# A change to a kernel

A Trainium2 kernel in Tile for eight cores. Each change is traced through the code before it is run; then its result is given, and at the end why.

## The inputs

From the reference program:

~~~python
kernel_name = 'mk_prb_d2_jaxref_r8_7000af'
~~~

The reference program's inputs, by name, type and shape, before any split over the cores:

~~~text
L0_attn_x: bfloat16 [16, 256, 128]
L0_attn_A_log: bfloat16 [128, 16]
L0_attn_D_param: bfloat16 [128]
L0_attn_W_bc: bfloat16 [128, 32]
L0_attn_W_dt: bfloat16 [128, 64]
L0_attn_W_dtproj: bfloat16 [64, 128]
L0_attn_b_dtproj: bfloat16 [128]
L0_ffn_gate_w: bfloat16 [8, 128]
L0_ffn_w1: bfloat16 [8, 128, 512]
L0_ffn_b1: bfloat16 [8, 512]
L0_ffn_w2: bfloat16 [8, 512, 128]
L0_ffn_b2: bfloat16 [8, 128]
L1_attn_W_Q: bfloat16 [128, 128]
L1_attn_W_K: bfloat16 [128, 128]
L1_attn_W_V: bfloat16 [128, 128]
L1_ffn_gamma: bfloat16 [128]
L1_ffn_beta: bfloat16 [128]
L1_ffn_Wg: bfloat16 [8, 128]
L1_ffn_bg: bfloat16 [8]
L1_ffn_W1: bfloat16 [8, 512, 128]
L1_ffn_b1: bfloat16 [8, 512]
L1_ffn_W2: bfloat16 [8, 128, 512]
L1_ffn_b2: bfloat16 [8, 128]
~~~

## The kernel

This version passes the check below.

~~~python
import numpy as np
import ml_dtypes
import concourse.bass as bass
from concourse import mybir
from concourse.libnrt import PhysicalAddress
from concourse.replica_groups import get_dma_mask_from_physical, logical_to_physical_core_id
AF = mybir.ActivationFunctionType
OP = mybir.AluOpType
AX = mybir.AxisListType
F32 = mybir.dt.float32
BF = mybir.dt.bfloat16
E, FO, TT = 8, 4, 4
EPS = 1e-5
NPE = 2
def input_shard_spec():
    return {"L0_attn_x": (("core_a", "core_b", "hbm"), None, None)}
def _constants():
    ident = np.eye(128, dtype=np.float32)
    blocksum = np.zeros((128, 128), np.float32)
    for p in range(128):
        blocksum[p, p // 16 * 16:p // 16 * 16 + 16] = 1.0
    rsum = np.zeros((128, 8), np.float32)
    for p in range(128):
        rsum[p, p // 16] = 1.0
    idb = np.zeros((128, 16, 16), np.float32)
    for p in range(128):
        for j in range(16):
            if j % 8 == p // 16:
                idb[p, p % 16, j] = 1.0
    sel = np.zeros((128, NPE + 1, 128), np.float32)
    sel[:, NPE] = np.eye(128, dtype=np.float32) - 1.0 / 128.0
    for g in range(NPE):
        for m in range(128):
            sel[8 * g + m // 16, g, m] = 1.0
    a = np.concatenate([ident, blocksum, rsum, idb.reshape(128, 256)], axis=1).astype(ml_dtypes.bfloat16)
    return a, sel.reshape(128, (NPE + 1) * 128).astype(ml_dtypes.bfloat16)
def kernel(tc, ins, outs):
    nc = tc.nc
    PSUM = bass.MemoryType.PSUM
    S, SP = nc.scalar, nc.sync
    ET = mybir.EngineType
    x_in = ins["L0_attn_x"]
    out = outs[0]
    ca, cs = _constants()
    cst_d = nc.inline_tensor(ca, name="own_consts")
    sel_d = nc.inline_tensor(cs, name="own_sel")
    ncst = ca.shape[1]
    with (
        tc.tile_pool(name="sb", bufs=1) as sb,
        tc.tile_pool(name="wk", bufs=2) as wk,
        tc.tile_pool(name="pm", bufs=1, space=PSUM) as pm,
        tc.tile_pool(name="px", bufs=1, space=PSUM) as px,
        tc.tile_pool(name="pacc", bufs=1, space=PSUM) as pacc,
    ):
        def T(shape, dt=F32, name=None):
            return sb.tile(shape, dt, name=name)
        o_sb = T([128, TT * 128], BF, "o_sb")
        with tc.manual_schedule(engines={ET.PE, ET.Activation, ET.DVE, ET.Pool}):
            _layers(tc, ins, x_in, cst_d, sel_d, ncst, T, wk, pm, px, pacc, o_sb)
        every = T([128, 8, TT * 128], BF, "every")
        of = out[:, :, :].rearrange("b l d -> (b l) d").rearrange("(r p t) d -> p r (t d)", r=8, t=TT)
        with tc.collective(replica_groups=[list(range(8))], shared_outs=[every[:]], sems=7) as cc:
            for arm in tc.SwitchCoreId([ET.Pool, ET.SP, ET.Activation], n=128):
                base = arm.logical - arm.logical % 8
                rank = arm.logical % 8
                root = logical_to_physical_core_id(base, arm.node_id_4)
                groups = ((1,), (2,), (4,), (5,), (3,), (6,), (7,))
                if rank:
                    recv = cc.sems[[rank in g for g in groups].index(True)]
                    pa = PhysicalAddress.from_phys(root, node_id=arm.node_id_4)
                    cc.remote_dma(every[:, rank], o_sb[:], remote_sem=recv, pid=pa.pnc, routing_id=pa.rid,
                                  dma_engine_mask=get_dma_mask_from_physical(int(arm) % 128, root))
                else:
                    cc.wait_entry_barrier(synchronizes=[every[:]])
                    SP.dma_start(out=of[:, 0], in_=o_sb[:])
                    for n, (g, recv) in enumerate(zip(groups, cc.sems)):
                        total = 0
                        for r in g:
                            src = logical_to_physical_core_id(base + r, arm.node_id_4)
                            total += bin(get_dma_mask_from_physical(src, root)).count("1")
                        own = every[:, g[0]:g[-1] + 1]
                        cc.wait_inc(recv, total, acquire=[own])
                        (S if n % 2 else SP).dma_start(out=of[:, g[0]:g[-1] + 1], in_=own)
def _layers(tc, ins, x_in, cst_d, sel_d, ncst, T, wk, pm, px, pacc, o_sb):
    nc = tc.nc
    PSUM = bass.MemoryType.PSUM
    V, S, G, PE, SP = nc.vector, nc.scalar, nc.gpsimd, nc.tensor, nc.sync
    fl = lambda a: a.rearrange("p t d -> p (t d)")
    x_sb = T([128, TT, 128], BF, "x_sb")
    SP.dma_start(out=x_sb[:], in_=x_in[:, :, :].rearrange("b l d -> (b l) d").rearrange("(p t) d -> p t d", t=TT))
    cst = T([128, ncst], BF, "cst")
    S.dma_start(out=cst[:], in_=cst_d[:, :])
    wdt = T([128, 64], BF, "wdt")
    SP.dma_start(out=wdt[:], in_=ins["L0_attn_W_dt"][:, :])
    wdtp = T([64, 128], BF, "wdtp")
    S.dma_start(out=wdtp[:], in_=ins["L0_attn_W_dtproj"][:, :])
    alog = T([128, 16], BF, "alog")
    SP.dma_start(out=alog[:], in_=ins["L0_attn_A_log"][:, :])
    brow = T([1, 128], BF, "brow")
    SP.dma_start(out=brow[:], in_=ins["L0_attn_b_dtproj"][:].unsqueeze(0))
    wbc = T([128, 32], BF, "wbc")
    SP.dma_start(out=wbc[:], in_=ins["L0_attn_W_bc"][:, :])
    sel = T([128, (NPE + 1) * 128], BF, "sel")
    SP.dma_start(out=sel[:], in_=sel_d[:, :])
    rows = T([19, 128], BF, "rows")
    SP.dma_start(out=rows[0:8, :], in_=ins["L0_ffn_gate_w"][:, :])
    SP.dma_start(out=rows[8:16, :], in_=ins["L1_ffn_Wg"][:, :])
    SP.dma_start(out=rows[16:17, :], in_=ins["L0_attn_D_param"][:].unsqueeze(0))
    SP.dma_start(out=rows[17:18, :], in_=ins["L1_ffn_gamma"][:].unsqueeze(0))
    SP.dma_start(out=rows[18:19, :], in_=ins["L1_ffn_beta"][:].unsqueeze(0))
    b1r = T([16, 512], BF, "b1r")
    SP.dma_start(out=b1r[0:8, :], in_=ins["L0_ffn_b1"][:, :])
    SP.dma_start(out=b1r[8:16, :], in_=ins["L1_ffn_b1"][:, :])
    b2a = T([128, 128], BF, "b2a")
    b2b = T([128, 128], BF, "b2b")
    wbp = T([128, TT, 128], BF, "wbp")
    for z in (b2a, b2b, wbp):
        G.memset(z[:], 0.0)
    SP.dma_start(out=b2a[0:8, :], in_=ins["L0_ffn_b2"][:, :])
    bgr = T([1, 8], BF, "bgr")
    SP.dma_start(out=bgr[:], in_=ins["L1_ffn_bg"][:].unsqueeze(0))
    cg = T([128, 2, 8], F32, "cg")
    w1a = [T([128, 2, 512], BF, f"w1a{i}") for i in range(4)]
    w2a = [T([128, 2, FO, 128], BF, f"w2a{i}") for i in range(4)]
    def load_w0(i):
        SP.dma_start(out=w1a[i][:], in_=ins["L0_ffn_w1"][2 * i:2 * i + 2].rearrange("e p f -> p e f"))
        SP.dma_start(out=w2a[i][:], in_=ins["L0_ffn_w2"][2 * i:2 * i + 2].rearrange("e (p o) d -> p e o d", o=FO))
    load_w0(0)
    ident = cst[:, 0:128]
    blocksum = cst[:, 128:256]
    rsum = cst[:, 256:264]
    idb = cst[:, 264:520].rearrange("p (h j) -> p h j", j=16)
    S.preload_act_table_set("natural_log_exp_and_others")
    ones = T([128, 128], BF, "ones")
    eps = T([128, 2], F32, "eps")
    V.memset(eps[:, 0:1], EPS)
    V.memset(eps[:, 1:2], EPS * EPS)
    V.memset(ones[:], 1.0)
    abar = T([128, 16, 2, 256], F32, "abar")
    V.memset(abar[:].rearrange("p g b l -> p (g b) l")[:, :, 0:1], 0.0)
    st = T([128, TT, 6], F32, "st")
    mv = T([128, TT, 2], F32, "mv")
    for t in range(TT):
        V.bn_stats(st[:, t, :], x_sb[:, t, :])
    for t in range(TT):
        V.bn_aggr(mv[:, t, :], st[:, t, :])
    lnv = T([128, TT], F32, "lnv")
    rstd = T([128, TT], F32, "rstd")
    nmr = T([128, TT], F32, "nmr")
    pad = pacc.tile([128, 128], F32, name="pad", tag="acc")
    def fill(n):
        for _ in range(n):
            PE.matmul(pad[:], lhsT=ones[:], rhs=ones[:], start=True, stop=True)
    fill(22)
    with (
        tc.tile_pool(name="pA", bufs=2, space=PSUM) as pA,
        tc.tile_pool(name="pA1", bufs=1, space=PSUM) as pA1,
    ):
        wdtT_ps = pA1.tile([64, 128], BF, name="wdtT_ps", tag="x")
        PE.transpose(wdtT_ps[:], wdt[:], ident)
        wdtT = T([64, 128], BF, "wdtT")
        S.copy(wdtT[:], wdtT_ps[:])
        S.activation(lnv[:], mv[:, :, 1], AF.Ln, bias=eps[:, 0:1])
        S.activation(rstd[:], lnv[:], AF.Exp, scale=-0.5)
        V.scalar_tensor_tensor(nmr[:], mv[:, :, 0], -1.0, rstd[:], OP.mult, OP.mult)
        xh = T([128, TT, 128], BF, "xh")
        for t in range(TT):
            if t < 3:
                V.tensor_scalar(xh[:, t, :], x_sb[:, t, :], mv[:, t, 0:1], rstd[:, t:t + 1], OP.subtract, OP.mult)
            else:
                S.activation(xh[:, t, :], x_sb[:, t, :], AF.Identity, bias=nmr[:, t:t + 1], scale=rstd[:, t:t + 1])
        xrT_ps = px.tile([128, TT, 128], BF, name="xrT_ps", tag="acx")
        for t in range(TT):
            PE.transpose(xrT_ps[:, t, :], x_sb[:, t, :], ident)
        wc_ps = pA1.tile([128, 128], F32, name="wc_ps", tag="x")
        PE.matmul(wc_ps[:], lhsT=wdtT[:], rhs=wdtp[:], start=True, stop=True)
        wc = T([128, 128], BF, "wc")
        S.copy(wc[:], wc_ps[:])
        expA = T([128, 16], F32, "expA")
        S.activation(expA[:], alog[:], AF.Exp)
        xrT = T([128, TT, 128], BF, "xrT")
        V.tensor_copy(xrT[:], xrT_ps[:])
        xhT_ps = pm.tile([128, TT, 128], BF, name="xhT_ps", tag="m")
        fill(8)
        for t in range(TT):
            PE.transpose(xhT_ps[:, t, :], xh[:, t, :], ident)
        bdt_ps = pA1.tile([128, 1], F32, name="bdt_ps", tag="x")
        PE.matmul(bdt_ps[:], lhsT=brow[:], rhs=ones[0:1, 0:1], start=True, stop=True)
        bdt = T([128, 1], F32, "bdt")
        V.tensor_copy(bdt[:], bdt_ps[:])
        xTn = T([128, 128, TT], BF, "xTn")
        for h in (slice(0, 64), slice(64, 128)):
            S.copy(xTn[:, h, :], xhT_ps[:].rearrange("d t p -> d p t")[:, h, :])
        xTnf = xTn[:].rearrange("d p t -> d (p t)")
        wbr = T([128, 2, 8, 16], BF, "wbr")
        selA = T([128, 128, 16], BF, "selA")
        def mk_selA(q):
            G.tensor_tensor(
                selA[:, 32 * q:32 * q + 32, :],
                ident[:, 32 * q:32 * q + 32].unsqueeze(2).to_broadcast([128, 32, 16]),
                expA[:].unsqueeze(1).to_broadcast([128, 32, 16]),
                OP.mult,
            )
        mk_selA(0)
        G.tensor_copy(wbr[:], wbc[:].rearrange("p (c n) -> p c n", c=2).unsqueeze(2).to_broadcast([128, 2, 8, 16]))
        for q in range(1, 4):
            mk_selA(q)
        selA2 = selA[:].rearrange("p d n -> p (d n)")
        z_ps = [pA.tile([128, 256], F32, name="z_ps", tag="a") for j in range(2)]
        zc = T([128, 512], F32, "zc")
        lz = T([128, 512], F32, "lz")
        delta = T([128, 512], BF, "delta")
        u = T([128, 512], BF, "u")
        hf = [slice(0, 256), slice(256, 512)]
        fill(6)
        rz = T([128, 512], F32, "rz")
        xT = T([128, TT, 128], BF, "xT")
        V.tensor_copy(xT[:], xhT_ps[:])
        for j in range(2):
            PE.matmul(z_ps[j][:], lhsT=wc[:], rhs=xTnf[:, hf[j]], start=True, stop=True)
        for j in range(2):
            S.activation(zc[:, hf[j]], z_ps[j][:], AF.Abs, bias=bdt[:])
            V.tensor_scalar(rz[:, hf[j]], z_ps[j][:], bdt[:], 0.0, OP.add, OP.max)
        fill(6)
        bc_ps = [px.tile([128, 512], F32, name="bc_ps0", tag="acx"), pm.tile([128, 512], F32, name="bc_ps1", tag="m")]
        for c in range(2):
            PE.matmul(bc_ps[c][:], lhsT=wbr[:, c].rearrange("p a n -> p (a n)"), rhs=xTnf, start=True, stop=True)
        fill(4)
        prep_ps = pacc.tile([128, 160], BF, name="prep_ps", tag="acc")
        rowsT_ps = prep_ps[:, 128:147]
        b1T_ps = prep_ps[:, 0:128].rearrange("p (a b) -> p a b", b=16)
        PE.transpose(rowsT_ps, rows[:], ident[:19, :19])
        for fo in range(FO):
            PE.transpose(b1T_ps[:, fo, :], b1r[:].rearrange("e (p o) -> e o p", o=FO)[:, fo, :], ident[:16, :16])
            PE.transpose(b1T_ps[:, FO + fo, :], b1r[:, fo * 128:(fo + 1) * 128], ident[:16, :16])
        for j in range(2):
            S.activation(zc[:, hf[j]], zc[:, hf[j]], AF.Exp, scale=-1.0)
        for j in range(2):
            S.activation(lz[:, hf[j]], zc[:, hf[j]], AF.Ln, bias=1.0)
        cols = T([128, 19], F32, "cols")
        b1T = T([128, 2 * FO, 16], F32, "b1T")
        wgT, dpar, gam, bet = cols[:, 8:16], cols[:, 16:17], cols[:, 17:18], cols[:, 18:19]
        bcr = T([128, 2, 512], BF, "bcr")
        S.copy(bcr[:, 0, :], bc_ps[0][:])
        for j in range(2):
            V.tensor_tensor(delta[:, hf[j]], rz[:, hf[j]], lz[:, hf[j]], OP.add)
        for j in range(2):
            V.tensor_tensor(u[:, hf[j]], delta[:, hf[j]], xTnf[:, hf[j]], OP.mult)
        V.tensor_copy(cols[:], rowsT_ps)
        V.tensor_copy(b1T[:], b1T_ps)
        gwT = T([128, 8], BF, "gwT")
        G.tensor_copy(gwT[:], cols[:, 0:8])
        diagD = T([128, 128], BF, "diagD")
        G.tensor_tensor(diagD[:], ident, dpar.to_broadcast([128, 128]), OP.mult)
        wgg = T([128, 8], F32, "wgg")
        wgh = T([128, 8], BF, "wgh")
        wgl = T([128, 8], BF, "wgl")
        wgb = T([128, 8], BF, "wgb")
        betr = T([128, 128], BF, "betr")
        G.tensor_tensor(wgg[:], wgT, gam.to_broadcast([128, 8]), OP.mult)
        G.tensor_copy(wgh[:], wgg[:])
        G.tensor_tensor(wgl[:], wgg[:], wgh[:], OP.subtract)
        G.tensor_copy(wgb[:], wgT)
        G.tensor_copy(betr[:], bet.to_broadcast([128, 128]))
        u_rep = T([128, 16, 512], BF, "u_rep")
        wqkv = T([128, 3, 128], BF, "wqkv")
        for g in (2, 6, 3, 8, 4, 9, 5, 10, 7, 11, 12, 13, 14, 15):
            SP.dma_start(out=u_rep[:, g, :], in_=u[8 * g:8 * g + 8, :].unsqueeze(1).to_broadcast([8, 16, 512]))
            if g == 10:
                load_w0(1)
            if g == 11:
                for j, n in enumerate(("W_Q", "W_K", "W_V")):
                    SP.dma_start(out=wqkv[:, j, :], in_=ins["L1_attn_" + n][:, :])
        load_w0(2)
        load_w0(3)
        xTf = fl(xT[:])
        b8 = lambda a: a[:].unsqueeze(2).to_broadcast([128, TT, 8])
        POOL_BX = {0: 6, 1: 8, 3: 9, 5: 10, 6: 11, 7: 12, 8: 13, 9: 14, 10: 15}
        bxs = [wk.tile([128, 512], BF, name="bx", tag="bx", bufs=16) for g in range(16)]
        def decay(k):
            s_ps = pA.tile([128, 2, 512], F32, name="s_ps", tag="a")
            for j in range(2):
                g = 2 * k + j
                PE.matmul(s_ps[:, j, :], lhsT=selA2[:, g * 128:(g + 1) * 128], rhs=delta[:], start=True, stop=True)
            S.activation(
                abar[:, 2 * k:2 * k + 2].rearrange("p g b l -> p (g b) l")[:, :, 1:256],
                s_ps[:].rearrange("p g (b l) -> p (g b) l", b=2)[:, :, 1:256],
                AF.Exp, scale=-1.0,
            )
        def decay1(g):
            s_ps = pA.tile([128, 512], F32, name="s_ps", tag="a")
            PE.matmul(s_ps[:], lhsT=selA2[:, g * 128:(g + 1) * 128], rhs=delta[:], start=True, stop=True)
            S.activation(abar[:, g, :, 1:256], s_ps[:].rearrange("p (b l) -> p b l", b=2)[:, :, 1:256], AF.Exp, scale=-1.0)
        def up_(g):
            up = pA1.tile([128, 512], F32, name="up", tag="x")
            PE.matmul(up[:], lhsT=sel[:, g * 128:(g + 1) * 128], rhs=u[:], start=True, stop=True)
            V.tensor_tensor(bxs[g][:], up[:], bcr[:, 0, :], OP.mult)
        def bx_(g, eng):
            eng.tensor_tensor(bxs[g][:], u_rep[:, g, :], bcr[:, 0, :], OP.mult)
        hss = {}
        def scan(g):
            hss[g] = wk.tile([128, 512], BF, name="hs", tag="hs", bufs=6)
            V.tensor_tensor_scan(hss[g][:], abar[:, g].rearrange("p b l -> p (b l)"), bxs[g][:], 0.0, OP.mult, OP.add)
            if g not in (13, 15):
                hx_(g, G)
            if g in POOL_BX:
                bx_(POOL_BX[g], G)
        def hx_(g, eng):
            eng.tensor_tensor(bxs[g][:], hss[g][:], bcr[:, 1, :], OP.mult)
        def ymm(g):
            for t in range(TT):
                PE.matmul(acc[t][:, 8 * g:8 * g + 8], lhsT=bxs[g][:].rearrange("q (p t) -> q t p", t=TT)[:, t, :], rhs=rsum,
                          start=False, stop=False, skip_group_check=True)
        S.copy(bcr[:, 1, :], bc_ps[1][:])
        def router_a(lg, name, gap=lambda: None):
            m8 = T([128, TT, 8], F32, name + "m8")
            for t in range(TT):
                V.max(m8[:, t, :], lg[:, t, :])
            gap()
            ex = T([128, TT, 8], F32, name + "ex")
            V.tensor_tensor(ex[:], lg[:], m8[:, :, 0:1].to_broadcast([128, TT, 8]), OP.subtract)
            mk = T([128, TT, 8], F32, name + "mk")
            V.tensor_tensor(mk[:], lg[:], m8[:, :, 1:2].to_broadcast([128, TT, 8]), OP.is_ge)
            return ex, mk
        def router_b(ex, mk, w_out, epsk, name, gap=lambda: None):
            zs = T([128, TT], F32, name + "zs")
            V.tensor_reduce(zs[:], ex[:], AX.X, OP.add)
            V.tensor_tensor(mk[:], mk[:], ex[:], OP.mult)
            gap()
            ss = T([128, TT], F32, name + "ss")
            V.tensor_reduce(ss[:], mk[:], AX.X, OP.add)
            V.scalar_tensor_tensor(ss[:], zs[:], epsk, ss[:], OP.mult, OP.add)
            V.reciprocal(ss[:], ss[:])
            V.tensor_tensor(w_out[:], mk[:], b8(ss), OP.mult)
            V.tensor_copy(wbp[:, :, 0:8], w_out[:])
            return wbp
        T_wT = {}
        def bias2(wb, b2, name, copy, first=False):
            wT_ps = pm.tile([128, 512], F32, name=name + "wT_ps", tag="m")
            for t in range(TT):
                PE.matmul(wT_ps[:, t * 128:(t + 1) * 128], lhsT=wb[:, t, :], rhs=ident, start=True, stop=True)
            yield
            wT = T_wT[name] = T([128, 512], BF, name + "wT")
            copy(wT[:], wT_ps[:])
            yield
            for t in range(TT):
                PE.matmul(acc[t], lhsT=wT[:, t * 128:(t + 1) * 128], rhs=b2[:], start=first and t % 2 == 0, stop=False, skip_group_check=True)
            yield
        decay1(0)
        up_(0)
        decay1(1)
        decay(1)
        scan(0)
        up_(1)
        bx_(2, V)
        scan(1)
        decay(2)
        lg_ps = pm.tile([128, TT + 1, 8], F32, name="lg_ps", tag="m")
        for t in range(TT):
            PE.matmul(lg_ps[:, t, :], lhsT=xrT[:, t, :], rhs=gwT[:], start=True, stop=True)
        PE.matmul(lg_ps[:, TT, :], lhsT=ones[:], rhs=gwT[:], start=True, stop=True)
        lg0 = T([128, TT, 8], F32, "lg0")
        gs0 = T([128, TT, 8], F32, "gs0")
        V.tensor_tensor(lg0[:], lg_ps[:, 0:TT, :], b8(rstd), OP.mult)
        bx_(3, V)
        V.tensor_tensor(gs0[:], lg_ps[:, TT:TT + 1, :].to_broadcast([128, TT, 8]), b8(nmr), OP.mult)
        scan(2)
        V.tensor_tensor(lg0[:], lg0[:], gs0[:], OP.add)
        bx_(4, V)
        decay(3)
        ex0, mk0 = router_a(lg0, "r0")
        scan(3)
        bx_(5, V)
        scan(4)
        decay(4)
        decay(5)
        decay(6)
        decay(7)
        S.activation(ex0[:], ex0[:], AF.Exp)
        S.preload_act_table_set("gelu_and_others")
        scan(5)
        w0 = T([128, TT, 8], F32, "w0")
        ach = [pacc.tile([128, 2, 128], F32, name="acc0", tag="acc"), px.tile([128, 2, 128], F32, name="acc1", tag="acx")]
        acc = [ach[t // 2][:, t % 2, :] for t in range(TT)]
        H2 = (slice(0, 2), slice(2, 4))
        def add_acc(src, start=False, halves=(0, 1)):
            for h in halves:
                PE.matmul(fl(ach[h][:]), lhsT=ident, rhs=fl(src[:, H2[h]]), start=start, stop=False, skip_group_check=True)
        add_acc(x_sb, start=True)
        for t in range(TT):
            PE.matmul(acc[t], lhsT=xT[:, t, :], rhs=diagD[:], start=False, stop=False, skip_group_check=True)
        st0 = {}
    with (
        tc.tile_pool(name="ph", bufs=3, space=PSUM, reuse_waits="tile") as ph,
        tc.tile_pool(name="po", bufs=2, space=PSUM, reuse_waits="tile") as po,
    ):
        def moe(w1_of, w2_of, xin, bias_of, nm, done, close, step, scaled=None):
            hT, oes, last = {}, {}, None
            def hidden(i):
                e, fo = divmod(i, FO)
                pool, tag = (po, "oe") if i == 3 else (ph, "h")
                h_ps = pool.tile([128, 512], F32, name=nm + "h_ps", tag=tag)
                PE.matmul(h_ps[:], lhsT=w1_of(e, fo), rhs=xin, start=True, stop=True)
                hT[i] = wk.tile([128, 512], BF, name=nm + "hT", tag="hT", bufs=6)
                return S.activation(hT[i][:], h_ps[:], AF.Gelu, bias=bias_of(e, fo))
            for i in range(E * FO + 2):
                if i < E * FO and i != 3:
                    last = hidden(i)
                if i == 2:
                    hidden(3)
                if scaled and i >= (E - 1) * FO:
                    if i < E * FO:
                        scaled(i, hT[i])
                    if i - 2 >= (E - 1) * FO:
                        step(i)
                        continue
                if i >= 2:
                    e, fo = divmod(i - 2, FO)
                    tail = e == E - 1
                    if fo == 0:
                        oes[e] = po.tile([128, TT, 128], F32, name=nm + "oe", tag="oe")
                        part = [oes[e][:, t, :] for t in range(TT)]
                        if tail:
                            part[TT - 1] = pm.tile([128, 128], F32, name=nm + "oex", tag="m")[:]
                    for t in ((3, 0, 1, 2) if tail else range(TT)):
                        PE.matmul(part[t], lhsT=hT[i - 2][:, t * 128:(t + 1) * 128], rhs=w2_of(e, fo),
                                  start=(fo == 0 and (t in (0, 3) if tail else t == 0)), stop=(fo == FO - 1), skip_group_check=True)
                    if fo == FO - 1:
                        if tail:
                            close(part)
                        else:
                            done(e, oes[e])
                step(i)
            return last
        def weigh(oe, w, e):
            tmp = wk.tile([128, TT, 128], BF, name="tmp", tag="tmp", bufs=5)
            V.tensor_tensor(tmp[:], oe[:], w[:, :, e:e + 1].to_broadcast([128, TT, 128]), OP.mult)
            return tmp
        SP.dma_start(out=b2b[0:8, :], in_=ins["L1_ffn_b2"][:, :])
        w1b = [T([128, 1024], BF, f"w1b{i}") for i in range(4)]
        w2b = [T([128, FO, 256], BF, f"w2b{i}") for i in range(4)]
        w1f = ins["L1_ffn_W1"][:, :, :].rearrange("e f d -> (e f) d")
        w2f = ins["L1_ffn_W2"][:, :, :].rearrange("e d f -> (e d) f")
        for i in range(4):
            SP.dma_start_transpose(out=w1b[i][:].unsqueeze(1), in_=w1f[1024 * i:1024 * i + 1024, :])
            SP.dma_start_transpose(out=w2b[i][:], in_=w2f[256 * i:256 * i + 256, :])
        wTr = T([128, 3, 128], BF, "wTr")
        wT1 = T([128, 3, 128], BF, "wT1")
        tmps = {}
        x1 = T([128, TT, 128], F32, "x1")
        tmp3 = T([128, 128], F32, "tmp3")
        def done0(e, oe):
            tmps[e] = weigh(oe, w0, e)
        wB = u_rep[:, 2, :]
        h7 = {}
        def scaled0(i, h):
            h7[i] = h
            if i in (28, 29):
                n = 512 if i == 28 else 256
                G.tensor_tensor(h[:, 0:n], h[:, 0:n], wB[:, 0:n], OP.mult)
            else:
                V.tensor_tensor(h[:], h[:], wB, OP.mult)
        def last0(i, ts=range(TT)):
            for t in ts:
                PE.matmul(acc[t], lhsT=h7[i][:, t * 128:(t + 1) * 128], rhs=w2a[3][:, 1, i - 28, :],
                          start=False, stop=False, skip_group_check=True)
        def comb(e):
            add_acc(tmps[e])
        scans = {5: (7,), 6: (8,), 10: (9,), 13: (10,), 14: (11,), 17: (12,), 20: (13,), 22: (14,)}
        ymms = {3: (2, 3), 7: (4,), 11: (5, 6), 14: (7,), 20: (8,), 23: (9,), 26: (10,), 27: (13,)}
        def step0(i):
            if i == 0:
                st0["wb"] = router_b(ex0, mk0, w0, 1e-9, "r0", lambda: bx_(7, V))
                scan(6)
            for g in scans.get(i, ()):
                scan(g)
                if g == 13:
                    hx_(g, V)
            if i == 29:
                hx_(15, V)
            if i == 1:
                for g in (0, 1):
                    ymm(g)
                cg_ps = pm.tile([128, 2, 8], F32, name="cg_ps", tag="m")
                PE.matmul(cg_ps[:, 0, :], lhsT=betr[:], rhs=wgb[:], start=True, stop=False)
                PE.matmul(cg_ps[:, 0, :], lhsT=ones[0:1, :], rhs=bgr[:], start=False, stop=True)
                PE.matmul(cg_ps[:, 1, :], lhsT=ones[:], rhs=wgh[:], start=True, stop=False)
                PE.matmul(cg_ps[:, 1, :], lhsT=ones[:], rhs=wgl[:], start=False, stop=True)
                st0["cg"] = cg_ps
            if i == 4:
                S.copy(cg[:], st0["cg"][:])
            if i in ymms:
                for g in ymms[i]:
                    ymm(g)
            if i == 15:
                st0["b2"] = bias2(st0["wb"], b2a, "r0", S.copy)
                next(st0["b2"])
            if i in (16, 19):
                next(st0["b2"])
            if i == 16:
                SP.dma_start(out=wB, in_=T_wT["r0"][E - 1:E, :].unsqueeze(1).to_broadcast([1, 128, 512]))
            if i in (11, 19, 25):
                e = {11: 0, 19: 2, 25: 4}[i]
                V.tensor_tensor(tmps[e + 1][:], tmps[e][:], tmps[e + 1][:], OP.add)
            if i == 25:
                scan(15)
            if i in (18, 22):
                comb({18: 1, 22: 3}[i])
            if i == 30:
                ymm(11)
                ymm(12)
            if i == 31:
                comb(5)
                ymm(14)
                last0(28)
                comb(6)
                ymm(15)
                V.tensor_tensor(h7[29][:, 256:512], h7[29][:, 256:512], wB[:, 256:512], OP.mult)
                for ts in ((2, 3), (0, 1)):
                    for u_ in (30, 29, 31):
                        last0(u_, ts)
                S.preload_act_table_set("natural_log_exp_and_others")
            if i == 6:
                st0["qk"] = pm.tile([128, 3, 128], F32, name="qk_ps", tag="m")
                for j in range(3):
                    PE.matmul(st0["qk"][:, j, :], lhsT=wqkv[:, j, :], rhs=ident, start=True, stop=True)
            if i == 8:
                wT_ps = st0["qk"]
                S.copy(wTr[:], wT_ps[:])
            if i == 10:
                wc1 = st0["wc1"] = pm.tile([128, 3, 128], F32, name="wc1_ps", tag="m")
                PE.matmul(wc1[:].rearrange("p a c -> p (a c)"), lhsT=sel[:, NPE * 128:(NPE + 1) * 128],
                          rhs=wTr[:].rearrange("p a c -> p (a c)"), start=True, stop=True)
            if i == 12:
                wT_ps = st0["wc1"]
                S.copy(wT1[:, 0, :], wT_ps[:, 0, :])
                S.copy(wT1[:, 1:3, :].rearrange("p a (d h) -> p a d h", h=16), wT_ps[:, 1:3, :].rearrange("p a (h d) -> p a d h", d=8))
        moe(lambda e, fo: w1a[e // 2][:, e % 2, :].rearrange("p (f o) -> p o f", o=FO)[:, fo, :],
            lambda e, fo: w2a[e // 2][:, e % 2, fo, :],
            xTf, lambda e, fo: b1T[:, fo, e:e + 1], "m0", done0, None, step0, scaled0)
        def transposed(src, name, pool, tag, order=range(TT)):
            ps = pool.tile([128, 512], BF, name=name + "_ps", tag=tag)
            for t in order:
                PE.transpose(ps[:, t * 128:(t + 1) * 128], src[:, t, :], ident)
            return ps
        x1h = T([128, TT, 128], BF, "x1h")
        x1l = T([128, TT, 128], BF, "x1l")
        st2 = T([128, TT, 6], F32, "st2")
        mv2 = T([128, TT, 2], F32, "mv2")
        S.copy(x1h[:, 2:4, :], ach[1][:])
        S.copy(x1h[:, 0:2, :], ach[0][:])
        for t in (2, 3, 0, 1):
            V.bn_stats(st2[:, t, :], acc[t])
        for t in range(TT):
            V.bn_aggr(mv2[:, t, :], st2[:, t, :])
        ln2 = T([128, 2, TT], F32, "ln2")
        rs2 = T([128, TT], F32, "rs2")
        rs3 = T([128, TT], F32, "rs3")
        s2 = T([128, TT], F32, "s2")
        s3 = T([128, TT], F32, "s3")
        pad2 = po.tile([128, 128], F32, name="pad2", tag="oe")
        def fill2(n):
            for _ in range(n):
                PE.matmul(pad2[:], lhsT=ones[:], rhs=ones[:], start=True, stop=True, skip_group_check=True)
        fill2(3)
        x1hT = T([128, 512], BF, "x1hT")
        for h in (1, 0):
            ps = ph.tile([128, 256], BF, name="x1hT_ps", tag="h")
            for t in (0, 1):
                PE.transpose(ps[:, t * 128:(t + 1) * 128], x1h[:, 2 * h + t, :], ident)
            S.copy(x1hT[:, 256 * h:256 * h + 256], ps[:])
        fill2(8)
        S.copy(x1[:, 0:2, :], ach[0][:])
        S.copy(x1[:, 2:4, :], ach[1][:])
        G.tensor_tensor(x1l[:], x1[:], x1h[:], OP.subtract)
        S.activation(ln2[:, 1, :], mv2[:, :, 1], AF.Ln, bias=eps[:, 1:2], scale=1.0 + EPS)
        S.activation(rs3[:], ln2[:, 1, :], AF.Exp, scale=-0.5)
        S.activation(ln2[:, 0, :], mv2[:, :, 1], AF.Ln, bias=eps[:, 0:1])
        S.activation(rs2[:], ln2[:, 0, :], AF.Exp, scale=-0.5)
        xsh = T([128, TT, 128], BF, "xsh")
        r21 = T([128, TT], F32, "r21")
        xp3 = T([128, 128], F32, "xp3")
        lg1 = T([128, TT, 8], F32, "lg1")
        gs1 = T([128, TT, 8], F32, "gs1")
        w1_ = T([128, TT, 8], F32, "w1_")
        qhd = lambda a: a.rearrange("p t (h d) -> p (t h) d", d=8)
        kdh = lambda a: a.rearrange("p t (d h) -> p (t d) h", h=16)
        hd4 = lambda a: a.rearrange("p t (h d) -> p t h d", d=8)
        bq = lambda a: a[:].rearrange("p t h -> p (t h)").unsqueeze(2).to_broadcast([128, 64, 8])
        bk = lambda a: a[:].rearrange("p t d -> p (t d)").unsqueeze(2).to_broadcast([128, 32, 16])
        bt = lambda a: a[:].unsqueeze(2).to_broadcast([128, TT, 128])
        mq = T([128, TT, 16], F32, "mq")
        mk = T([128, TT, 8], F32, "mk")
        zq = T([128, TT, 16], F32, "zq")
        zk = T([128, TT, 8], F32, "zk")
        subq = T([128, TT, 128], F32, "subq")
        subk = T([128, TT, 128], F32, "subk")
        eq = T([128, TT, 128], BF, "eq")
        ek = T([128, TT, 128], BF, "ek")
        sq = T([128, TT, 128], BF, "sq")
        z4 = T([128, 64, 4], F32, "z4")
        z2 = T([128, 64, 2], F32, "z2")
        vt = T([128, TT, 128], BF, "vt")
        ao = T([128, TT, 128], BF, "ao")
        accS = T([128, TT, 128], F32, "accS")
        pre = T([128, TT, 128], F32, "pre")
        def qkv_mm(j, pool=pm, tag="m"):
            ps = pool.tile([128, TT, 128], F32, name="qk_ps", tag=tag)
            for t in range(TT):
                PE.matmul(ps[:, t, :], lhsT=x1hT[:, t * 128:(t + 1) * 128], rhs=wT1[:, j, :], start=True, stop=True)
            return ps
        def logits1():
            lg1_ps = pm.tile([128, TT, 8], F32, name="lg1_ps", tag="m")
            for t in range(TT):
                tk = slice(t * 128, (t + 1) * 128)
                PE.matmul(lg1_ps[:, t, :], lhsT=x1hT[:, tk], rhs=wgh[:], start=True, stop=False)
                PE.matmul(lg1_ps[:, t, :], lhsT=x1hT[:, tk], rhs=wgl[:], start=False, stop=False)
                PE.matmul(lg1_ps[:, t, :], lhsT=x1lT[:, tk], rhs=wgh[:], start=False, stop=True)
            V.tensor_tensor(gs1[:], cg[:, 1:2, :].to_broadcast([128, TT, 8]), b8(s3), OP.mult)
            V.tensor_reduce(zk[:].rearrange("p t d -> p (t d)"), kdh(ek[:]), AX.X, OP.add)
            V.tensor_tensor(gs1[:], gs1[:], cg[:, 0:1, :].to_broadcast([128, TT, 8]), OP.add)
            V.tensor_tensor(lg1[:], lg1_ps[:], b8(rs3), OP.mult)
            V.reciprocal(zk[:], zk[:])
            V.tensor_tensor(lg1[:], lg1[:], gs1[:], OP.add)
            V.reciprocal(zq[:], zq[:])
        xfT = T([128, 512], BF, "xfT")
        x1lT = T([128, 512], BF, "x1lT")
        q_ps = qkv_mm(0, ph, "h")
        k_ps = qkv_mm(1, ph, "h")
        x1lT_ps = transposed(x1l, "x1lT", po, "oe")
        v_ps = qkv_mm(2)
        V.tensor_reduce(mq[:].rearrange("p t h -> p (t h)"), qhd(q_ps[:]), AX.X, OP.max)
        V.scalar_tensor_tensor(s3[:], mv2[:, :, 0], -1.0, rs3[:], OP.mult, OP.mult)
        for t in (3, 2):
            G.tensor_tensor(xp3[:], x1[:, t, :], rs3[:, t:t + 1].to_broadcast([128, 128]), OP.mult)
            G.tensor_tensor(xsh[:, t, :], xp3[:], s3[:, t:t + 1].to_broadcast([128, 128]), OP.add)
        def xsh_(t):
            S.activation(xsh[:, t, :], x1[:, t, :], AF.Identity, bias=s3[:, t:t + 1], scale=rs3[:, t:t + 1])
        xsh_(0)
        for h in (slice(0, 2), slice(2, 4)):
            V.tensor_tensor(qhd(subq[:, h]), qhd(q_ps[:, h]), mq[:, h].rearrange("p t h -> p (t h)").unsqueeze(2).to_broadcast([128, 32, 8]), OP.subtract)
        V.tensor_reduce(mk[:].rearrange("p t d -> p (t d)"), kdh(k_ps[:]), AX.X, OP.max)
        fill2(6)
        for t in range(TT):
            S.activation(eq[:, t, :], subq[:, t, :], AF.Exp, scale=rs2[:, t:t + 1])
        xsh_(1)
        fill2(16)
        xsT_ps = transposed(xsh, "xsT", ph, "h")
        for h in (slice(0, 2), slice(2, 4)):
            V.tensor_tensor(kdh(subk[:, h]), kdh(k_ps[:, h]), mk[:, h].rearrange("p t d -> p (t d)").unsqueeze(2).to_broadcast([128, 16, 16]), OP.subtract)
        for t in range(TT):
            S.activation(ek[:, t, :], subk[:, t, :], AF.Exp, scale=rs2[:, t:t + 1])
        V.tensor_copy(vt[:], v_ps[:])
        V.tensor_copy(x1lT[:], x1lT_ps[:])
        V.tensor_scalar(xfT[:], xsT_ps[:], gam, bet, OP.mult, OP.add)
        G.tensor_tensor(z4[:], qhd(eq[:])[:, :, 0:4], qhd(eq[:])[:, :, 4:8], OP.add)
        G.tensor_tensor(z2[:], z4[:, :, 0:2], z4[:, :, 2:4], OP.add)
        G.tensor_tensor(zq[:].rearrange("p t h -> p (t h)"), z2[:, :, 0], z2[:, :, 1], OP.add)
        V.scalar_tensor_tensor(s2[:], mv2[:, :, 0], -1.0, rs2[:], OP.mult, OP.mult)
        G.tensor_scalar(r21[:], rs2[:], 1.0, None, OP.add)
        G.tensor_tensor(accS[:], x1[:], bt(r21), OP.mult)
        G.tensor_tensor(accS[:], accS[:], bt(s2), OP.add)
        S.preload_act_table_set("gelu_and_others")
        fill2(6)
        def att(t, eng, tag):
            same = {"p2": "p1", "b1": "a1", "b2": "a2"}
            W = lambda shape, n, dt=BF: wk.tile([128] + shape, dt, name=tag + n, tag=tag + same.get(n, n), bufs=1)
            p1 = W([8, 8, 16], "p1")
            eng.tensor_tensor(p1[:], ek[:, t, :].rearrange("p (d h) -> p d h", h=16).unsqueeze(2).to_broadcast([128, 8, 8, 16]),
                              vt[:, t, :].rearrange("p (e h) -> p e h", h=16).unsqueeze(1).to_broadcast([128, 8, 8, 16]), OP.mult)
            yield
            a1 = W([8, 8, 8], "a1")
            eng.tensor_tensor(a1[:], p1[:, :, :, 0:8], p1[:, :, :, 8:16], OP.add)
            yield
            a2 = W([8, 8, 4], "a2")
            eng.tensor_tensor(a2[:], a1[:, :, :, 0:4], a1[:, :, :, 4:8], OP.add)
            yield
            a3 = W([8, 8, 2], "a3")
            eng.tensor_tensor(a3[:], a2[:, :, :, 0:2], a2[:, :, :, 2:4], OP.add)
            yield
            te = W([8, 8], "te")
            eng.tensor_tensor(te[:].rearrange("p e d -> p d e"), a3[:, :, :, 0], a3[:, :, :, 1], OP.add)
            yield
            p2 = W([16, 8, 8], "p2")
            eng.tensor_tensor(p2[:], sq[:, t, :].rearrange("p (h d) -> p h d", d=8).unsqueeze(2).to_broadcast([128, 16, 8, 8]),
                              te[:].unsqueeze(1).to_broadcast([128, 16, 8, 8]), OP.mult)
            yield
            b1 = W([16, 8, 4], "b1")
            eng.tensor_tensor(b1[:], p2[:, :, :, 0:4], p2[:, :, :, 4:8], OP.add)
            yield
            b2 = W([16, 8, 2], "b2")
            eng.tensor_tensor(b2[:], b1[:, :, :, 0:2], b1[:, :, :, 2:4], OP.add)
            yield
            eng.tensor_tensor(ao[:, t, :].rearrange("p (h e) -> p h e", e=8), b2[:, :, :, 0], b2[:, :, :, 1], OP.add)
            yield
        def done1(e, oe):
            if e < 6:
                tmps[e] = weigh(oe, w1_, e)
                if e < 5:
                    G.tensor_tensor(accS[:], accS[:], tmps[e][:], OP.add)
            else:
                for t in range(TT):
                    V.scalar_tensor_tensor(pre[:, t, :], oe[:, t, :], w1_[:, t, e:e + 1], pre[:, t, :], OP.mult, OP.add)
        def close1(oe):
            S.activation(tmp3[:], oe[3], AF.Identity, scale=w1_[:, 3, E - 1:E])
            G.tensor_tensor(o_sb[:, 384:512], tmp3[:], pre[:, 3, :], OP.add)
            for t in range(TT - 1):
                V.scalar_tensor_tensor(o_sb[:, t * 128:(t + 1) * 128], oe[t], w1_[:, t, E - 1:E], pre[:, t, :], OP.mult, OP.add)
        st1 = {}
        attq = []
        pops = {6: 1, 7: 1, 8: 1, 9: 2, 10: 2, 11: 2, 12: 1, 13: 1, 14: 1, 15: 1, 17: 2, 18: 2, 19: 1, 20: 1, 21: 1, 22: 1, 23: 1}
        def step1(i):
            if i == 1:
                fill2(8)
            if i == 2:
                ex1, mk1 = st1["ra"]
                S.activation(ex1[:], ex1[:], AF.Tanh, scale=0.5)
                first = lambda: next(st1["first"])
                V.tensor_scalar(ex1[:], ex1[:], -1.0, 1.0, OP.mult, OP.add)
                first()
                V.reciprocal(ex1[:], ex1[:])
                first()
                V.tensor_scalar(ex1[:], ex1[:], 2.0, -1.0, OP.mult, OP.add)
                first()
                st1["wb"] = router_b(ex1, mk1, w1_, 1e-8, "r1", first)
            if i == 0:
                logits1()
                st1["ra"] = router_a(lg1, "r1", lambda: V.tensor_tensor(zk[:], zk[:], b8(rs2), OP.mult))
                pool = att(3, G, "g")
                for n, _ in enumerate(pool):
                    if n == 0:
                        G.tensor_tensor(qhd(sq[:]), qhd(eq[:]), bq(zq), OP.mult)
                        G.tensor_tensor(hd4(sq[:]), hd4(sq[:]), zk[:].unsqueeze(2).to_broadcast([128, TT, 16, 8]), OP.mult)
                gens = [att(t, V, f"v{t}") for t in range(3)]
                st1["first"] = gens[0]
                next(gens[0])
                order = [gens[1], gens[2]] * 5 + [gens[0], gens[1]] * 4 + [gens[2]] * 4
                attq.extend(order)
            for _ in range(pops.get(i, 0)):
                if attq:
                    next(attq.pop(0), None)
            if i == 12:
                st1["b2"] = bias2(st1["wb"], b2b, "r1", V.tensor_copy, first=True)
                next(st1["b2"])
            if i in (14, 18):
                next(st1["b2"])
            if i == 27:
                while attq:
                    next(attq.pop(0), None)
                add_acc(ao)
            if i == 28:
                comb(5)
                for h in (1, 0):
                    V.tensor_tensor(pre[:, H2[h]], ach[h][:], accS[:, H2[h]], OP.add)
        moe(lambda e, fo: w1b[e // 2][:, (e % 2) * 512 + fo * 128:(e % 2) * 512 + (fo + 1) * 128],
            lambda e, fo: w2b[e // 2][:, fo, (e % 2) * 128:(e % 2 + 1) * 128],
            xfT[:], lambda e, fo: b1T[:, FO + fo, 8 + e:9 + e], "m1", done1, close1, step1)
~~~

## The check

Each version is built for the chip and then run in the instruction-level simulator with its race detector on. The run must end, and the outputs must be finite and agree with the reference within bounds. A version can fail by a data race, a semaphore race, a deadlock, NaN or inf, wrong values, a read of memory that it has not written, or a refusal by the build. The simulator fills memory that was never written with NaN and refuses most reads of bytes that still belong to an earlier tile. Tile gives a tile its slot at its first write; tiles of one tag take their slots in the order in which the code first writes them, while other ready work may be reordered; a deadlock over slots is found when the kernel is built.

## Change 1, to the kernel above

~~~diff
--- before.py
+++ after.py
@@ -458,8 +458,14 @@
             if i in (28, 29):
                 n = 512 if i == 28 else 256
                 G.tensor_tensor(h[:, 0:n], h[:, 0:n], wB[:, 0:n], OP.mult)
+            elif i == 30:
+                V.tensor_tensor(h[:], h[:], wB, OP.mult)
             else:
-                V.tensor_tensor(h[:], h[:], wB, OP.mult)
+                for k in (29, 31, 31):
+                    n = slice(0, 256) if k == 31 and len(h7) == 5 else slice(256, 512)
+                    V.tensor_tensor(h7[k][:, n], h7[k][:, n], wB[:, n], OP.mult)
+                    if k == 31:
+                        h7[32] = None
         def last0(i, ts=range(TT)):
             for t in ts:
                 PE.matmul(acc[t], lhsT=h7[i][:, t * 128:(t + 1) * 128], rhs=w2a[3][:, 1, i - 28, :],
@@ -499,8 +505,8 @@
                 next(st0["b2"])
             if i == 16:
                 SP.dma_start(out=wB, in_=T_wT["r0"][E - 1:E, :].unsqueeze(1).to_broadcast([1, 128, 512]))
-            if i in (11, 19, 25):
-                e = {11: 0, 19: 2, 25: 4}[i]
+            if i in (11, 19):
+                e = {11: 0, 19: 2}[i]
                 V.tensor_tensor(tmps[e + 1][:], tmps[e][:], tmps[e + 1][:], OP.add)
             if i == 25:
                 scan(15)
@@ -510,15 +516,16 @@
                 ymm(11)
                 ymm(12)
             if i == 31:
+                comb(4)
                 comb(5)
                 ymm(14)
                 last0(28)
                 comb(6)
                 ymm(15)
-                V.tensor_tensor(h7[29][:, 256:512], h7[29][:, 256:512], wB[:, 256:512], OP.mult)
-                for ts in ((2, 3), (0, 1)):
-                    for u_ in (30, 29, 31):
-                        last0(u_, ts)
+                last0(30)
+                last0(29)
+                last0(31, (2, 3))
+                last0(31, (0, 1))
                 S.preload_act_table_set("natural_log_exp_and_others")
             if i == 6:
                 st0["qk"] = pm.tile([128, 3, 128], F32, name="qk_ps", tag="m")
@@ -551,8 +558,6 @@
         S.copy(x1h[:, 0:2, :], ach[0][:])
         for t in (2, 3, 0, 1):
             V.bn_stats(st2[:, t, :], acc[t])
-        for t in range(TT):
-            V.bn_aggr(mv2[:, t, :], st2[:, t, :])
         ln2 = T([128, 2, TT], F32, "ln2")
         rs2 = T([128, TT], F32, "rs2")
         rs3 = T([128, TT], F32, "rs3")
@@ -571,7 +576,9 @@
             S.copy(x1hT[:, 256 * h:256 * h + 256], ps[:])
         fill2(8)
         S.copy(x1[:, 0:2, :], ach[0][:])
-        S.copy(x1[:, 2:4, :], ach[1][:])
+        for t in range(TT):
+            V.bn_aggr(mv2[:, t, :], st2[:, t, :])
+        V.tensor_copy(x1[:, 2:4, :], ach[1][:])
         G.tensor_tensor(x1l[:], x1[:], x1h[:], OP.subtract)
         S.activation(ln2[:, 1, :], mv2[:, :, 1], AF.Ln, bias=eps[:, 1:2], scale=1.0 + EPS)
         S.activation(rs3[:], ln2[:, 1, :], AF.Exp, scale=-0.5)
@@ -637,13 +644,13 @@
         def xsh_(t):
             S.activation(xsh[:, t, :], x1[:, t, :], AF.Identity, bias=s3[:, t:t + 1], scale=rs3[:, t:t + 1])
         xsh_(0)
+        xsh_(1)
         for h in (slice(0, 2), slice(2, 4)):
             V.tensor_tensor(qhd(subq[:, h]), qhd(q_ps[:, h]), mq[:, h].rearrange("p t h -> p (t h)").unsqueeze(2).to_broadcast([128, 32, 8]), OP.subtract)
         V.tensor_reduce(mk[:].rearrange("p t d -> p (t d)"), kdh(k_ps[:]), AX.X, OP.max)
         fill2(6)
         for t in range(TT):
             S.activation(eq[:, t, :], subq[:, t, :], AF.Exp, scale=rs2[:, t:t + 1])
-        xsh_(1)
         fill2(16)
         xsT_ps = transposed(xsh, "xsT", ph, "h")
         for h in (slice(0, 2), slice(2, 4)):
@@ -696,8 +703,10 @@
         def done1(e, oe):
             if e < 6:
                 tmps[e] = weigh(oe, w1_, e)
-                if e < 5:
+                if e < 3:
                     G.tensor_tensor(accS[:], accS[:], tmps[e][:], OP.add)
+                elif e > 3:
+                    V.tensor_tensor(tmps[e][:], tmps[e][:], tmps[e - 1][:], OP.add)
             else:
                 for t in range(TT):
                     V.scalar_tensor_tensor(pre[:, t, :], oe[:, t, :], w1_[:, t, e:e + 1], pre[:, t, :], OP.mult, OP.add)
@@ -742,13 +751,14 @@
             if i == 12:
                 st1["b2"] = bias2(st1["wb"], b2b, "r1", V.tensor_copy, first=True)
                 next(st1["b2"])
-            if i in (14, 18):
+            if i in (13, 19):
                 next(st1["b2"])
             if i == 27:
                 while attq:
                     next(attq.pop(0), None)
+            if i == 28:
                 add_acc(ao)
-            if i == 28:
+            if i == 29:
                 comb(5)
                 for h in (1, 0):
                     V.tensor_tensor(pre[:, H2[h]], ach[h][:], accS[:, H2[h]], OP.add)
~~~

### Trace

1. The diff, in order.
 - `scaled0`: the i = 31 branch now multiplies `h7[29]` and `h7[31]` by `wB` in column halves on V, and adds a key `h7[32]`.
 - `step0`: the i = 25 sum of `tmps[4]` into `tmps[5]` goes; `comb(4)` is added at i = 31; the `last0` order changes (PSUM `ach`).
 - `bn_aggr` into `mv2` moves below `fill2(8)`; the copy of `x1[:, 2:4]` goes from S to V.
 - `xsh_(1)` moves up next to `xsh_(0)`.
 - `done1`: `accS` takes experts 0 to 2; `tmps[4]` and `tmps[5]` chain on V.
 - `step1`: the `bias2` steps move from 14, 18 to 13, 19; `add_acc(ao)` moves from 27 to 28; `comb(5)` and the write of `pre` move from 28 to 29.

2. `scaled0`. For i = 28 and 29 the G branch runs, and for i = 30 V multiplies the whole tile. At i = 31, `h7[i] = h` has already run, so the keys are 28 to 31 and `len(h7)` is 4.
 - First trip, k = 29: `slice(256, 512)`. G covered 0:256 of that tile.
 - Second trip, k = 31: length 4, so `slice(256, 512)`; then `h7[32] = None` makes the length 5.
 - Third trip, k = 31: length 5, so `slice(0, 256)`.
 Each column is scaled exactly once. `last0` indexes only 28 to 31, so the None is never sliced.

3. Is `h7[29]` scaled before it is multiplied? `moe` calls `scaled(i, hT[i])` before `step(i)`, so the V writes precede `last0(29)` in program order, and the tile dependency makes PE wait for V and G. The removed V line in `step0` has its replacement in trip one. V waits in the k = 31 trips for the Gelu of tile 31, whose `hidden(31)` matmul is ahead of step 31 on PE, so no cycle forms.

4. Expert sums of layer 0. `tmps[1]` holds 0+1 (`comb(1)` at 18) and `tmps[3]` holds 2+3 (`comb(3)` at 22). `comb(4)`, `comb(5)`, `comb(6)` at 31 add 4, 5 and 6 singly; expert 7 arrives through `last0`. Nothing is missing or doubled.
 Does holding `tmps[4]` until 31 starve the tag `tmp`, with `bufs=5`? Allocations 0 to 4 fill five slots; `tmps[5]` (i = 25) can take the slot of `tmps[0]`, last read at 11, and `tmps[6]` (i = 29) that of `tmps[1]`, last read at 18. Neither needs `tmps[4]`, so no slot cycle arises.

5. The `last0` reorder only permutes additions with `start=False` into `ach`. Both `S.copy(x1h...)` reads come after all of them and depend on them.

6. `mv2`. The writers are now after `fill2(8)`, and the first reader is `S.activation(ln2[:, 1, :], mv2[:, :, 1], ...)`, still later in the text. `st2` is filled above by `bn_stats`. `V.tensor_copy(x1[:, 2:4, :], ach[1][:])` has one PSUM input and an fp32 SBUF output, which VectorE may do. `G` reads `x1` for `x1l` afterwards and depends on both halves. Same-bank reads by S and V are serialized by the bank tracking, so no collision opens here.

7. `xsh_(1)` reads `x1`, `s3` and `rs3`. `V.scalar_tensor_tensor(s3[:], ...)` writes all four columns above `xsh_(0)`, and `rs3` is written by S earlier. The reader `transposed(xsh, ...)` is below. Closed.

8. `done1`. For e = 0, 1, 2 G adds to `accS`; e = 3 only weighs; e = 4 gives `tmps[4]` = 3+4; e = 5 gives `tmps[5]` = 3+4+5. `comb(5)` then adds that sum into `ach`. The experts are complete, provided `comb(5)` runs after done1(5), at i = 4·5+5 = 25. It does. Slots: the sixth layer-1 tile can reuse the slot of layer-1 `tmps[0]` once G has read it, and the G work ahead of that read does not wait for V at i = 25.

9. `bias2` for "r1": matmul into `wT_ps` at 12, copy at 13, accumulation with `first=True` at 19. Its `start=True` still precedes `add_acc(ao)` at 28 and `comb(5)` at 29. The tag `m` is next taken by `oex` at i = 30, after the copy. `attq` is drained at 27, so `ao` is complete at 28.

10. `pre`. Its declaration is `pre = T([128, TT, 128], F32, "pre")`, a slot of the pool `sb` under its own name. Its writers are the `V.tensor_tensor(pre[:, H2[h]], ach[h][:], accS[:, H2[h]], OP.add)` in `step1` and the `else` arm of `done1`:
 `V.scalar_tensor_tensor(pre[:, t, :], oe[:, t, :], w1_[:, t, e:e + 1], pre[:, t, :], OP.mult, OP.add)`, which also reads it.
 Which comes first now? The second `moe` passes no `scaled`, so every i takes the plain path. At i = 29, `divmod(27, 4)` is (6, 3): `fo == FO - 1`, not tail, so `done(6, oes[6])` runs inside the loop body. `step(i)` stands at the end of that body, so `step1(29)` comes after it.
 Before the change, `pre` was written in `step1(28)`, one trip ahead of `done1(6)`. After it, the order on V is: four `scalar_tensor_tensor` reads of `pre`, then the two writes from `ach + accS`.

11. Could something reorder the two or fill `pre` earlier? V belongs to `tc.manual_schedule(engines={... ET.DVE ...})`, and dependencies follow trace order, so the later add is a write after these reads. No memset touches `pre`. The first read therefore meets bytes that nothing has written, filled with NaN.
 The following add overwrites `pre` with finite values, so expert 6's contribution would be lost and `close1` would give wrong output for tokens routed there. That is a second consequence, met later.

12. Ranking. Everything outside `pre` closes. The read of `pre` in `done1(6)` before its first write is certain on every schedule and comes before the lost expert could show in an output. Any NaN from it would be a symptom of that same read. The forecast is a failure by a read of memory never written, at layer 1, i = 29.

Verdict before the run: it reads memory that it has not written, or goes out of bounds (chance of passing: 3 in 100).

### Result

The version read memory that it had not written, or went out of bounds.

~~~text
concourse.bass_interp.WorkerFailure: Worker process crashed during simulation: 1 (exit code 1), 2 (exit code 1), 3 (exit code 1), 4 (exit code 1), 5 (exit code 1), 6 (exit code 1), 7 (exit code 1), 8 (exit code 1)
Worker 1 raised RuntimeError: Attempt to read data for sbuf tensor pre_999 (id: 187) accessed memory that's uninitialized
(The other workers' errors are in this exception's `raised`, and on stderr.)
~~~

## Trying a fix

Step 10 found it: worker 1's `pre_999` (id 187) is `pre`, read by `done1(6)` inside trip 29 before `step1(29)` writes it. The guard must return to `i == 28`, behind `add_acc(ao)`; seeding `pre` elsewhere would still lose expert 6.

~~~diff
--- before.py
+++ after.py
@@ -759,5 +759,5 @@
             if i == 28:
                 add_acc(ao)
-            if i == 29:
+            if i == 28:
                 comb(5)
                 for h in (1, 0):
~~~

`step1(28)` now writes both halves of `pre` one trip before `done1(6)`, and `tmps[5]` has held experts 3 to 5 since trip 25. `accS` supplies 0 to 2, so each expert counts once. `add_acc(ao)` still precedes `comb(5)` in trip 28. No tile or slot is added. What remains is a fault hidden by the crash, such as bf16 rounding of the three-expert sum, which seems small. Chance of passing: 94 in 100.

The patched version passed the check.

The pass confirms that seeding `pre` in trip 28 closes the uninitialized read; the patched version was not run on a chip. This cures the fault and gives up only the one-trip delay of `comb(5)` and the seeding. The try's "must return to `i == 28`" is too strong, and its claim that seeding `pre` elsewhere would still lose expert 6 is false: by the code, `done1` could also run those lines before its `else` loop when `e` is 6 and keep that expert, which no run tested. Only a seeding whose write from `ach` and `accS` still comes after `done1(6)` loses it. Whether the bf16 sum is as exact as before is not shown beyond the bounds.

## Why change 1 failed

The rule is that an accumulator's seed precedes its first read-modify-write. It comes from the code, where `moe` calls `done` before `step(i)`, and from the message, a refused read of unwritten bytes. The first kernel was protected by seeding at i = 28. A chip would be harmed too (not run): the Trainium skill's PSUM page states that VectorE's queue is strict FIFO, so the later add overwrites `pre` and expert 6's weighted output is lost.

The trace in hindsight. The forecast before the first run was right. Steps 10 and 11 decided it, and they hold: at i = 29 `done1(6)` precedes `step1(29)`. Recounted: `len(h7)` is 4 on entering the `else` arm of `scaled0` at i = 31, `done1(5)` falls at i = 25, and `oex` at i = 30. The result settles that the first read of `pre` is refused as uninitialized; it stops there, so the lost expert 6 of step 11 was not observed. The patched version keeps the change's other edits, including `add_acc(ao)` at 28, and passed.

To carry over. When a step that seeds an accumulator moves to a later trip of a loop, check on which trip, and where in the loop body, the first read-modify-write of it runs; here the callback before `step(i)` in trip 29 read `pre` first.
